# A change to a kernel

A Trainium2 kernel in Tile. Each change is traced through the code before it is run; then its result is given, and at the end why.

## The inputs

The reference program's inputs, by name, type and shape:

~~~text
L0_attn_x: float32 [4, 2048, 512]
L0_attn_ln_g: float32 [512]
L0_attn_ln_b: float32 [512]
L0_attn_W_qkv: float32 [512, 1536]
L0_attn_b_qkv: float32 [1536]
L0_attn_W_gate: float32 [512, 512]
L0_attn_b_gate: float32 [512]
L0_attn_W_proj: float32 [512, 512]
L0_attn_b_proj: float32 [512]
L0_ffn_U1: float32 [512, 128]
L0_ffn_V1: float32 [128, 2048]
L0_ffn_b1: float32 [2048]
L0_ffn_U2: float32 [2048, 128]
L0_ffn_V2: float32 [128, 512]
L0_ffn_b2: float32 [512]
~~~

## The kernel

This version passes the check below.

~~~python
from contextlib import ExitStack
import concourse.bass as bass
import concourse.tile as tile
from concourse import mybir
from concourse._compat import with_exitstack
from concourse.masks import make_identity, make_upper_triangular
F32 = mybir.dt.float32
I32 = mybir.dt.int32
AF = mybir.ActivationFunctionType
ALU = mybir.AluOpType
AX = mybir.AxisListType
P = 128
EPS = 1e-5
@with_exitstack
def tile_linear_attention_block(
    ctx: ExitStack,
    tc: tile.TileContext,
    x: bass.AP,
    ln_g: bass.AP,
    ln_b: bass.AP,
    w_qkv: bass.AP,
    b_qkv: bass.AP,
    w_gate: bass.AP,
    b_gate: bass.AP,
    w_proj: bass.AP,
    b_proj: bass.AP,
    u1: bass.AP,
    v1: bass.AP,
    b1: bass.AP,
    u2: bass.AP,
    v2: bass.AP,
    b2: bass.AP,
    out: bass.AP,
):
    nc = tc.nc
    B, T, D = x.shape
    DH = 32
    H = D // DH
    NK = D // P
    HG = P // DH
    FF = v1.shape[1]
    NF = FF // P
    R = u1.shape[1]
    NJ = 4
    NP = 2
    BT = NP * P
    NC = B * T // P
    SEQ = T // P
    assert D == 512 and R == P and T % (NJ * P) == 0
    xf = x.flatten_outer_dims()
    of = out.flatten_outer_dims()
    const = ctx.enter_context(tc.tile_pool(name="const", bufs=1))
    xp = ctx.enter_context(tc.tile_pool(name="xp", bufs=12))
    work = ctx.enter_context(tc.tile_pool(name="work", bufs=1))
    psum = ctx.enter_context(tc.tile_pool(name="psum", bufs=1, space=bass.MemoryType.PSUM))
    dram = ctx.enter_context(tc.tile_pool(name="dram", bufs=1, space=bass.MemoryType.DRAM))
    def bank(name):
        return psum.tile([P, 512], F32, tag="bank", bufs=6, name=name)
    x_of = {}
    def load_x(c):
        t = xp.tile([P, D], F32, tag="x", name=f"x_{c}")
        nc.sync.dma_start(t, xf[bass.ts(c, P), :])
        x_of[c] = t
    def columns(src, n, name, queue):
        t = const.tile([P, n], F32, tag=name, name=name)
        queue.dma_start(t, src.rearrange("(k p) -> p k", p=P))
        return t
    def weights(src, name):
        k, n = src.shape[0] // P, src.shape[1]
        t = const.tile([P, k, n], F32, tag=name, name=name)
        step = max(1, k // 4)
        pieces = []
        for c in range(0, k, step):
            pieces.append(
                lambda c=c: nc.sync.dma_start(
                    t[:, c : c + step, :],
                    src[c * P : (c + step) * P, :].rearrange("(k p) n -> p k n", p=P),
                )
            )
        return t, pieces
    def load(pieces):
        for piece in pieces:
            piece()
    def row(src, tag, bufs, name, queue):
        t = work.tile([1, D], F32, tag=tag, bufs=bufs, name=name)
        queue.dma_start(t, src.unsqueeze(0))
        return t
    load_x(0)
    bg_one = row(b_gate, "a", 4, "bg_one", nc.scalar)
    bp_one = row(b_proj, "oT", 1, "bp_one", nc.scalar)
    b2_one = row(b2, "back", 1, "b2_one", nc.scalar)
    b_col = columns(ln_b, NK, "b_col", nc.scalar)
    g_col = columns(ln_g, NK, "g_col", nc.scalar)
    B11, B21, B22, T4, T1, T2, T3 = range(7)
    B12 = T3
    NH = NK // 2
    wgv = const.tile([P, 7, NH, D], F32, tag="wgv", name="wgv")
    wqk = const.tile([P, 7, NH, D], F32, tag="wqk", name="wqk")
    def load_half(t, slot, src, half, col):
        for k in range(NH):
            at = (half * NH + k) * P
            nc.sync.dma_start(t[:, slot, k, :], src[at : at + P, col : col + D])
    load_half(wgv, B11, w_gate, 0, 0)
    load_half(wgv, B21, w_gate, 1, 0)
    for c in range(1, NJ):
        load_x(c)
    load_half(wgv, B12, w_qkv, 0, 2 * D)
    load_half(wgv, B22, w_qkv, 1, 2 * D)
    load_half(wqk, B11, w_qkv, 0, 0)
    load_half(wqk, B21, w_qkv, 1, 0)
    bqkv_one = [row(b_qkv[bass.ts(n, D)], "a", 4, f"bqkv_one_{n}", nc.sync) for n in range(3)]
    load_half(wqk, B12, w_qkv, 0, D)
    load_half(wqk, B22, w_qkv, 1, D)
    for c in range(NJ, 2 * NJ):
        load_x(c)
    wp, pieces = weights(w_proj, "wp")
    load(pieces)
    b1_col = columns(b1, NF, "b1_col", nc.sync)
    u1_sb, pieces = weights(u1, "u1_sb")
    load(pieces)
    v1_sb, pieces = weights(v1, "v1_sb")
    load(pieces)
    u2_sb, pieces = weights(u2, "u2_sb")
    load(pieces)
    v2_sb, pieces = weights(v2, "v2_sb")
    load(pieces)
    def rows(t, slots):
        return [t[:, slot, k, :] for slot in slots for k in range(NH)]
    rows_of = [rows(wqk, (B11, B21)), rows(wqk, (B12, B22)), rows(wgv, (B12, B22))]
    rows_gate = rows(wgv, (B11, B21))
    ident = const.tile([P, P], F32, tag="ident", name="ident")
    make_identity(nc, ident)
    causal = const.tile([P, P], F32, tag="causal", name="causal")
    make_upper_triangular(nc, causal, val=1.0, diag=True)
    keep = const.tile([P, NK, P + 1], F32, tag="keep", name="keep")
    nc.gpsimd.memset(keep, 1.0)
    nc.gpsimd.memset(keep[:, :, 0:1], 0.0)
    eps_col = const.tile([P, 1], F32, tag="eps_col", name="eps_col")
    nc.gpsimd.memset(eps_col, EPS)
    first_root = const.tile([P, 1], F32, tag="first_root", name="first_root")
    nc.scalar.activation(first_root, eps_col, AF.Sqrt)
    def new_moments(name):
        return work.tile([P, NJ, nc.vector.BN_AGGR_DIM], F32, tag="mv", bufs=5, name=name)
    def moments(src, mv, j):
        st = work.tile([P, nc.vector.BN_STATS_DIM], F32, tag="st", bufs=3, name="st")
        nc.vector.bn_stats(st, src)
        nc.vector.bn_aggr(mv[:, j, :], st)
    def inverse_root(v, tag, name):
        n = v.shape[-1]
        sd = work.tile([P, 2 * NJ], F32, tag="sd", bufs=2, name=f"sd_{name}")[:, 0:n]
        nc.scalar.activation(sd, v, AF.Sqrt)
        rs = work.tile([P, 2 * NJ], F32, tag=tag, bufs=5, name=f"{tag}_{name}")[:, 0:n]
        nc.vector.reciprocal(rs, sd)
        return rs
    def inverse_root_by_steps(v, tag, name):
        n = v.shape[-1]
        rs = work.tile([P, 2 * NJ], F32, tag=tag, bufs=5, name=f"{tag}_{name}")[:, 0:n]
        nc.gpsimd.tensor_scalar(
            rs.bitcast(I32), v.bitcast(I32), -0.5, float(0x5F3759DF), ALU.mult, ALU.add
        )
        t = work.tile([P, 2 * NJ], F32, tag="newton_t", name=f"newton_t_{name}")[:, 0:n]
        for _ in range(3):
            nc.gpsimd.tensor_mul(t, rs, rs)
            nc.gpsimd.tensor_mul(t, t, v)
            nc.gpsimd.tensor_scalar(t, t, -0.5, 1.5, ALU.mult, ALU.add)
            nc.gpsimd.tensor_mul(rs, rs, t)
        return rs
    def variances(n, name):
        return work.tile([P, 2 * NJ], F32, tag="newton_v", bufs=2, name=f"v_{name}")[:, 0:n]
    def normalizer(mean, rs, name, engine):
        n = rs.shape[-1]
        shift = work.tile([P, NJ], F32, tag="shift", bufs=6, name=f"shift_{name}")[:, 0:n]
        engine.tensor_mul(shift, mean, rs)
        engine.tensor_scalar_mul(shift, shift, -1.0)
        return rs, shift
    def normalized(src, norm, j, name):
        t = work.tile([P, D], F32, tag="xn", bufs=2, name=name)
        rs, shift = norm
        nc.scalar.activation(
            t, src, AF.Identity, scale=rs[:, j : j + 1], bias=shift[:, j : j + 1]
        )
        return t
    def features_first(src, name):
        ps = bank(name)
        for k in range(NK):
            nc.tensor.transpose(ps[:, bass.ts(k, P)], src[:, bass.ts(k, P)], ident)
        return ps.rearrange("p (g t) -> p g t", t=P)
    NQ = P // DH
    def blocks(src, name):
        st = work.tile([P, NQ, NK, DH], F32, tag="blocks", bufs=3, name=f"blocks_{name}")
        nc.vector.transpose(
            st.rearrange("p j k t -> p k j t"), src.rearrange("p (k j m) -> p k j m", k=NK, m=DH)
        )
        return st
    back = []
    def transfers_back():
        while back:
            back.pop(0)()
    def turned_in_quarters(src, to, name):
        st = blocks(src, name)
        dr = dram.tile([P, NQ, P], F32, tag="dr", bufs=6, name=f"dr_{name}")
        nc.sync.dma_start(dr, st.rearrange("p j k t -> p j (k t)"))
        transfers_back()
        def read():
            for i in range(NQ):
                nc.sync.dma_start(
                    to[:, i].rearrange("p k t -> p (k t)"),
                    dr[i * DH : (i + 1) * DH].rearrange("m j f -> j m f"),
                )
        back.append(read)
    features = []
    def features_back():
        while features:
            features.pop(0)()
    def turned(src, new_tile, name):
        st = blocks(src, name)
        dr = dram.tile([DH, NQ, NK, NQ, DH], F32, tag="drn", bufs=2, name=f"drn_{name}")
        for i in range(NQ):
            nc.sync.dma_start(
                dr[:, :, :, i, :].rearrange("m j k t -> m (j k) t"),
                st[i * DH : (i + 1) * DH].rearrange("m j k t -> m (j k) t"),
            )
        features.append(
            lambda: nc.sync.dma_start(
                new_tile().rearrange("p k t -> p (k t)"),
                dr.rearrange("m j k i t -> j m (k i t)"),
            )
        )
    first_norm = {}
    def first_norm_factors(chunks, mv):
        n = len(chunks)
        at = slice(chunks[0] % NJ, chunks[-1] % NJ + 1)
        name = str(chunks[0])
        inverse, engine = inverse_root_by_steps, nc.gpsimd
        if chunks[0] < 2 * NJ:
            inverse, engine = inverse_root, nc.vector
        v = variances(2 * n, name)
        engine.tensor_scalar_add(v[:, 0:n], mv[:, at, 1], EPS)
        engine.tensor_scalar(v[:, n:], mv[:, at, 1], 1.0 + EPS, EPS * EPS, ALU.mult, ALU.add)
        rs = inverse(v, "rs_o", name)
        norm = normalizer(mv[:, at, 0], rs[:, n:], f"o{name}", engine)
        back = work.tile([P, NJ], F32, tag="unscale", bufs=2, name=f"unscale_{name}")[:, 0:n]
        engine.tensor_mul(back, rs[:, 0:n], rs[:, n:])
        engine.tensor_mul(back, back, v[:, n:])
        for n, c in enumerate(chunks):
            first_norm[c] = norm, n, back[:, n : n + 1]
    xlT_of = {}
    def normalize_chunk(c):
        norm, n, _ = first_norm[c]
        xl = normalized(x_of[c], norm, n, f"xl_{c}")
        def new_tile():
            if c not in xlT_of:
                xlT_of[c] = work.tile([P, NK, P], F32, tag="xlT", bufs=2, name=f"xlT_{c}")
            return xlT_of[c]
        if c >= NJ:
            return lambda: turned(xl, new_tile, f"xl_{c}")
        return lambda: nc.scalar.copy(new_tile(), features_first(xl, f"ps_xl_{c}"))
    def project(c, w, name):
        ps = bank(name)
        for k in range(NK):
            nc.tensor.matmul(
                ps, xlT_of[c][:, k, :], w[k], start=(k == 0), stop=(k == NK - 1)
            )
        return ps
    def temp(name):
        return work.tile([P, D], F32, tag="tmp", bufs=5, name=name)
    def gate_of(c):
        ps = project(c, rows_gate, f"ps_g_{c}")
        gate = new_gate(c)
        gate_input(c, gate, ps)
        return gate
    def new_gate(c):
        return work.tile([P, D], F32, tag="gate", bufs=2, name=f"gate_{c}")
    def gate_input(c, gate, product):
        nc.vector.scalar_tensor_tensor(gate, product, first_norm[c][2], bg_row, ALU.mult, ALU.add)
    def sigmoid_of(c, gate):
        total = work.tile([P, 1], F32, tag="total", bufs=NJ, name=f"total_{c}")
        nc.scalar.activation(gate, gate, AF.Sigmoid, accum_out=total)
        rg = work.tile([P, 1], F32, tag="rg", bufs=NJ, name=f"rg_{c}")
        return total, rg
    def gate_factor(total, rg):
        nc.vector.tensor_scalar(rg, total, 1.0 / D, EPS, ALU.mult, ALU.add)
        nc.vector.reciprocal(rg, rg)
    def combinations(c):
        a, b = xlT_of[c], xlT_of[c + 1]
        s = work.tile([P, 4, NH, P], F32, tag="combos", name=f"combos_{c}")
        lo, hi = slice(0, NH), slice(NH, NK)
        nc.gpsimd.tensor_add(s[:, 0], b[:, lo], b[:, hi])
        nc.gpsimd.tensor_sub(s[:, 1], s[:, 0], a[:, lo])
        nc.gpsimd.tensor_sub(s[:, 2], a[:, lo], b[:, lo])
        nc.gpsimd.tensor_sub(s[:, 3], a[:, hi], s[:, 1])
        return s
    def half_product(ps, stationary, w, slot, more=False):
        for k in range(NH):
            nc.tensor.matmul(
                ps,
                stationary[:, k, :],
                w[:, slot, k, :],
                start=(k == 0 and not more),
                stop=(k == NH - 1),
                skip_group_check=True,
            )
    def gates_and_values(c, s, meanwhile):
        a, b = xlT_of[c], xlT_of[c + 1]
        lo, hi = slice(0, NH), slice(NH, NK)
        ps1 = bank(f"ps_g_{c}")
        half_product(ps1, a[:, lo], wgv, B11)
        t1 = temp(f"g1_{c}")
        nc.scalar.copy(t1, ps1)
        ps2 = bank(f"ps_gu_{c}")
        half_product(ps2, s[:, 1], wgv, T2)
        u2 = temp(f"gu2_{c}")
        nc.vector.tensor_add(u2, ps2, t1)
        ps5 = bank(f"ps_g_{c + 1}")
        half_product(ps5, s[:, 2], wgv, T3)
        u3 = temp(f"gu3_{c}")
        nc.vector.tensor_add(u3, ps5, u2)
        meanwhile()
        half_product(ps1, a[:, hi], wgv, B21, more=True)
        g0 = new_gate(c)
        gate_input(c, g0, ps1)
        done = [sigmoid_of(c, g0)]
        half_product(ps5, b[:, hi], wgv, T4, more=True)
        g1 = new_gate(c + 1)
        nc.vector.tensor_add(g1, ps5, u2)
        gate_input(c + 1, g1, g1)
        done.append(sigmoid_of(c + 1, g1))
        loaded = work.tile([P, 1], F32, tag="loaded", name=f"loaded_{c}")
        nc.scalar.activation(loaded, eps_col, AF.Gelu_apprx_tanh)
        ps3 = bank(f"ps_gt_{c}")
        half_product(ps3, s[:, 0], wgv, T1)
        t5 = temp(f"g5_{c}")
        nc.vector.tensor_add(t5, ps3, bqkv_row[:, 2 * D : 3 * D])
        v0 = new_values(c)
        nc.gpsimd.tensor_add(v0, u2, t5)
        ps4 = bank(f"ps_v_{c}")
        half_product(ps4, s[:, 3], wgv, B22)
        v1 = new_values(c + 1)
        nc.gpsimd.tensor_add(v1, u3, t5)
        nc.vector.tensor_add(v0, ps4, v0)
        for n, g in enumerate((g0, g1)):
            gate_factor(*done[n])
            gates[c + n] = g, done[n][1]
        values[c], values[c + 1] = v0, v1
    def queries_and_keys(c, s, meanwhile):
        a, b = xlT_of[c], xlT_of[c + 1]
        bq, bkq = bqkv_row[:, 0:D], bqkv_row[:, D : 2 * D]
        def half(ps, stationary, slot, more=False):
            half_product(ps, stationary, wqk, slot, more)
        def square(c, n, t):
            gate, rg = gates[c]
            nc.vector.scalar_tensor_tensor(t, t, 0.0, gate, ALU.max, ALU.mult)
            if n == 0:
                nc.scalar.activation(t, t, AF.Square, scale=rg)
                nc.scalar.activation(t, t, AF.Identity, bias=eps_col)
                return t
            sq = work.tile([P, D], F32, tag="k", bufs=3, name=f"k_{c}")
            nc.scalar.activation(sq, t, AF.Square, scale=rg)
            return sq
        ps1 = bank(f"ps_q_{c}")
        half(ps1, a[:, 0:NH], B11)
        t1 = temp(f"t1_{c}")
        nc.vector.tensor_add(t1, ps1, bq)
        ps2 = bank(f"ps_u2_{c}")
        half(ps2, s[:, 1], T2)
        u2 = temp(f"u2_{c}")
        nc.vector.tensor_add(u2, ps2, t1)
        half(ps1, a[:, NH:NK], B21, more=True)
        nc.vector.tensor_add(t1, ps1, bq)
        q0 = square(c, 0, t1)
        ps3 = bank(f"ps_t5_{c}")
        half(ps3, s[:, 0], T1)
        t5 = temp(f"t5_{c}")
        nc.vector.tensor_add(t5, ps3, bkq)
        u4 = temp(f"u4_{c}")
        nc.gpsimd.tensor_add(u4, u2, t5)
        qT0 = turn_queries(c, q0)
        ps5 = bank(f"ps_q_{c + 1}")
        half(ps5, s[:, 2], T3)
        u3 = temp(f"u3_{c}")
        nc.vector.tensor_add(u3, ps5, u2)
        meanwhile()
        ps4 = bank(f"ps_k_{c}")
        half(ps4, s[:, 3], B22)
        nc.vector.tensor_add(u4, ps4, u4)
        k0 = square(c, 1, u4)
        nc.gpsimd.tensor_add(u3, u3, t5)
        half(ps5, b[:, NH:NK], T4, more=True)
        kq0 = turn_keys(c, k0)
        nc.vector.tensor_add(u2, ps5, u2)
        q1 = square(c + 1, 0, u2)
        k1 = square(c + 1, 1, u3)
        transfers_back()
        def second():
            qT1 = turn_queries(c + 1, q1)
            kq1 = turn_keys(c + 1, k1)
            pairs[c + 1] = k1, qT1, kq1
        pairs[c] = k0, qT0, kq0
        return second
    def values_of(c):
        ps = project(c, rows_of[2], f"ps_v_{c}")
        values[c] = v = new_values(c)
        nc.vector.tensor_add(v, ps, bqkv_row[:, 2 * D : 3 * D])
    def new_values(c):
        return work.tile([P, D], F32, tag="v", bufs=3, name=f"v_{c}")
    state = {"S": None, "sums": None, "bank": None}
    def turn_queries(c, q):
        qT = work.tile([P, NQ, NK, DH], F32, tag="qT", bufs=3, name=f"qT_{c}")
        turned_in_quarters(q, qT, f"q_{c}")
        return qT
    def turn_keys(c, k):
        t = work.tile([P, NQ, NK, DH], F32, tag="kq", bufs=2, name=f"kq_{c}")
        turned_in_quarters(k, t, f"k_{c}")
        nc.gpsimd.tensor_scalar_add(k, k, EPS)
        return t
    def new_keys(c):
        kT = work.tile([P, NK, P + 1], F32, tag="kT", bufs=2, name=f"kT_{c}")
        if c % SEQ == 0:
            nc.gpsimd.memset(kT[:, :, 0:1], 0.0)
        else:
            nc.gpsimd.tensor_copy(kT[:, :, 0:1], state["sums"][:, :, P : P + 1])
        return kT
    def keys_of(kT, kq):
        nc.scalar.activation(
            kT[:, :, 1 : P + 1].rearrange("p k (i t) -> p k i t", t=DH),
            kq.rearrange("p i k t -> p k i t"),
            AF.Identity,
            bias=eps_col,
        )
    def sums_of(c, kT, qT):
        sums = work.tile([P, NK, P + 1], F32, tag="sums", name=f"sums_{c}")
        flat = "p g t -> p (g t)"
        nc.vector.tensor_tensor_scan(
            sums.rearrange(flat),
            keep.rearrange(flat),
            kT.rearrange(flat),
            0.0,
            ALU.mult,
            ALU.add,
        )
        state["sums"] = sums
        qs = work.tile([P, NK, P], F32, tag="qsum", name=f"qsum_{c}")
        nc.gpsimd.tensor_mul(
            qs.rearrange("p k (i t) -> p k i t", t=DH),
            qT.rearrange("p i k t -> p k i t"),
            sums[:, :, 1 : P + 1].rearrange("p k (i t) -> p k i t", t=DH),
        )
        return qs
    def scores_of(c, qT, kT):
        ps = [bank(f"ps_a_{c}_{r}") for r in range(HG)]
        for g in range(NK):
            for r in range(HG):
                rows = slice(r * DH, (r + 1) * DH)
                nc.tensor.matmul(
                    ps[r][:, bass.ts(g, P)],
                    kT[rows, g, 1 : P + 1],
                    qT[rows, :, g, :],
                    start=True,
                    stop=True,
                )
        scores = []
        for r in range(HG):
            a = work.tile([P, NK, P], F32, tag="a", bufs=4, name=f"a_{c}_{r}")
            nc.vector.tensor_tensor(
                a,
                ps[r].rearrange("p (g t) -> p g t", t=P),
                causal.unsqueeze(1).to_broadcast([P, NK, P]),
                ALU.mult,
            )
            scores.append(a)
        return scores
    def inverse_denominators(c, qs):
        back = work.tile([P, NK, P], F32, tag="back", name=f"back_{c}")
        nc.vector.transpose(back.rearrange("p g t -> p (g t)"), qs.rearrange("p g t -> p (g t)"))
        den = work.tile([P, H], F32, tag="den", bufs=2, name=f"den_{c}")
        nc.vector.reduce_sum(den, back.rearrange("p g (r d) -> p (g r) d", d=DH), axis=AX.X)
        nc.vector.tensor_scalar_add(den, den, EPS)
        nc.vector.reciprocal(den, den)
        inv = work.tile([P, NK, P], F32, tag="back", name=f"inv_{c}")
        nc.vector.transpose(
            inv.rearrange("p g t -> p (g t)"), den.unsqueeze(2).to_broadcast([P, H, DH])
        )
        return inv
    def weighted(c, scores, qT, k, v, inv):
        S = state["S"]
        first = c % SEQ == 0
        num = bank(f"ps_n_{c}")
        if not first:
            for g in range(NK):
                for r in range(HG):
                    rows = slice(r * DH, (r + 1) * DH)
                    nc.tensor.matmul(
                        num[rows, bass.ts(g, P)],
                        S[rows, g, :],
                        qT[rows, :, g, :],
                        start=(g == 0),
                        stop=False,
                        skip_group_check=True,
                    )
        for g in range(NK):
            for r in range(HG):
                h = g * HG + r
                nc.tensor.matmul(
                    num[r * DH : (r + 1) * DH, bass.ts(g, P)],
                    v[:, h * DH : (h + 1) * DH],
                    scores[r][:, g, :],
                    start=first and g == 0,
                    stop=True,
                    skip_group_check=True,
                )
        oT = work.tile([P, NK, P], F32, tag="oT", name=f"oT_{c}")
        nc.vector.tensor_tensor(oT, num.rearrange("p (g t) -> p g t", t=P), inv, ALU.mult)
        if c % SEQ != SEQ - 1:
            if first:
                state["bank"] = psum.tile([P, 512], F32, tag="S", name=f"ps_S_{c}")
            for g in range(NK):
                for r in range(HG):
                    h = slice((g * HG + r) * DH, (g * HG + r + 1) * DH)
                    nc.tensor.matmul(
                        state["bank"][r * DH : (r + 1) * DH, bass.ts(g, DH)],
                        k[:, h],
                        v[:, h],
                        start=first and g == 0,
                        stop=True,
                        skip_group_check=True,
                    )
            new = work.tile([P, NK, DH], F32, tag="S", bufs=2, name=f"S_{c}")
            nc.vector.tensor_copy(
                new, state["bank"][:, 0 : NK * DH].rearrange("p (g e) -> p g e", e=DH)
            )
            state["S"] = new
        return oT
    def project_out(c, oT, mv):
        ps = bank(f"ps_p_{c}")
        for g in range(NK):
            nc.tensor.matmul(ps, oT[:, g, :], wp[:, g, :], start=(g == 0), stop=(g == NK - 1))
        xt = x_of[c]
        nc.vector.tensor_add(xt, ps, xt)
        moments(xt, mv, c % NJ)
    x2T_of = {}
    def second_norm(chunks, mv):
        at = slice(chunks[0] % NJ, chunks[-1] % NJ + 1)
        name = str(chunks[0])
        v = variances(len(chunks), f"f{name}")
        nc.gpsimd.tensor_scalar_add(v, mv[:, at, 1], EPS)
        rs = inverse_root_by_steps(v, "rs_f", name)
        norm = normalizer(mv[:, at, 0], rs, f"f{name}", nc.gpsimd)
        def normalize(n, c):
            b, j = divmod(c, NP)
            if b not in x2T_of:
                x2T_of[b] = work.tile([P, NP, NQ, NK, DH], F32, tag="x2T", name=f"x2T_{b}")
            xt = x_of[c]
            x2 = normalized(xt, norm, n, f"x2_{c}")
            nc.gpsimd.tensor_add(xt, xt, b2_row)
            to = x2T_of[b][:, j]
            if c < NC - 1:
                turned_in_quarters(x2, to, f"x2_{c}")
                return None
            return lambda: nc.scalar.copy(
                to.rearrange("p i k t -> p k i t"),
                features_first(x2, f"ps_x2_{c}").rearrange("p k (i t) -> p k i t", t=DH),
            )
        return [lambda n=n, c=c: normalize(n, c) for n, c in enumerate(chunks)]
    def feed_forward(b):
        x2T = x2T_of.pop(b)
        held = {"h": {}}
        def down():
            ps = bank(f"ps_P_{b}")[:, 0:BT]
            for k in range(NK):
                nc.tensor.matmul(
                    ps,
                    u1_sb[:, k, :],
                    x2T[:, :, :, k, :].rearrange("p j i t -> p (j i) t"),
                    start=(k == 0),
                    stop=(k == NK - 1),
                )
            if b < NC // NP - 1:
                held["p"] = work.tile([P, BT], F32, tag="pT", name=f"pT_{b}")
            else:
                held["p"] = temp(f"pT_{b}")[:, 0:BT]
            nc.vector.tensor_copy(held["p"], ps)
        def hidden(f):
            ps = bank(f"ps_h_{b}_{f}")[:, 0:BT]
            nc.tensor.matmul(ps, v1_sb[:, 0, bass.ts(f, P)], held["p"], start=True, stop=True)
            h = work.tile([P, BT], F32, tag="h", bufs=3, name=f"h_{b}_{f}")
            nc.scalar.activation(h, ps, AF.Gelu_apprx_tanh, bias=b1_col[:, f : f + 1])
            held["h"][f] = h
        def gather(f):
            nc.tensor.matmul(
                held["q"], u2_sb[:, f, :], held["h"].pop(f), start=(f == 0), stop=(f == NF - 1)
            )
        def both(f):
            if f < NF:
                hidden(f)
            if f == 2:
                held["q"] = psum.tile([P, 512], F32, tag="acc", name=f"ps_Q_{b}")[:, 0:BT]
            if f >= 2:
                gather(f - 2)
            if f == NF + 1:
                held["qs"] = work.tile([P, BT], F32, tag="pT", name=f"qs_{b}")
                nc.vector.tensor_copy(held["qs"], held["q"])
        def up(j):
            c = b * NP + j
            ps = bank(f"ps_u_{c}")
            nc.tensor.matmul(ps, held["qs"][:, bass.ts(j, P)], v2_sb[:, 0, :], start=True, stop=True)
            xt = x_of.pop(c)
            nc.vector.tensor_add(xt, ps, xt)
            nc.sync.dma_start(of[bass.ts(c, P), :], xt)
        return (
            [down]
            + [lambda f=f: both(f) for f in range(NF + 2)]
            + [lambda j=j: up(j) for j in range(NP)]
        )
    rest = []
    def pump(n):
        for _ in range(min(n, len(rest))):
            rest.pop(0)()
    ones = keep[:, 0, 1 : P + 1]
    bg_row = const.tile([P, D], F32, tag="bg_row", name="bg_row")
    bqkv_row = const.tile([P, 3 * D], F32, tag="bqkv_row", name="bqkv_row")
    bp_row = const.tile([P, D], F32, tag="bp_row", name="bp_row")
    b2_row = const.tile([P, D], F32, tag="b2_row", name="b2_row")
    def spread(to, one, name):
        ps = bank(name)
        nc.tensor.matmul(ps, ones[0:1, :], one, start=True, stop=True)
        return lambda: nc.scalar.copy(to, ps)
    offsets = {}
    def offset_terms(n):
        t = offsets[n] = temp(f"offset_{n}")
        nc.vector.tensor_scalar_mul(t, rows_of[n][0], b_col[:, 0:1])
        for k in range(1, NK):
            nc.vector.scalar_tensor_tensor(
                t, rows_of[n][k], b_col[:, k : k + 1], t, ALU.mult, ALU.add
            )
        nc.vector.tensor_add(t[0:1, :], t[0:1, :], bqkv_one[n])
    def gain_in_weights(n, engine):
        for k in range(NK):
            w, gain = rows_of[n][k], g_col[:, k : k + 1]
            if engine is nc.scalar:
                engine.activation(w, w, AF.Copy, scale=gain)
            else:
                engine.tensor_scalar_mul(w, w, gain)
    def offset_sum(n):
        cols = slice(n * D, (n + 1) * D)
        ps = bank(f"ps_b_{n}")
        nc.tensor.matmul(ps, ones, offsets.pop(n), start=True, stop=True)
        if n == 1:
            nc.vector.tensor_sub(bqkv_row[:, cols], ps, bqkv_row[:, 0:D])
        else:
            nc.scalar.copy(bqkv_row[:, cols], ps)
    ctx.enter_context(tc.manual_schedule())
    mv_first = mv_second = None
    gates, values = {}, {}
    pairs = {}
    keys = {}
    combos = {}
    waiting = []
    def combine(c):
        combos[c] = combinations(c)
    def first_moments(n):
        nonlocal mv_first
        if n >= NC:
            return
        if n % NJ == 0:
            mv_first = new_moments(f"mv_{n // NJ}")
        moments(x_of[n], mv_first, n % NJ)
        if n % NJ == NJ - 1:
            first_norm_factors(range(n + 1 - NJ, n + 1), mv_first)
    def new_keys_in_step(c):
        kT = new_keys(c)
        keys_of(kT, pairs[c][2])
        keys[c] = kT, None
    def sums_and_products(c):
        if c not in keys:
            new_keys_in_step(c)
        kT = keys[c][0]
        keys[c] = kT, sums_of(c, kT, pairs[c][1])
    def scores_in_step(e):
        return scores_of(e, pairs[e][1], keys[e][0])
    def denominators_in_step(e):
        nc.gpsimd.tensor_add(x_of[e], x_of[e], bp_row)
        return inverse_denominators(e, keys[e][1])
    def rest_of_attention(e, scores, inv):
        return weighted(e, scores, pairs[e][1], pairs[e][0], values.pop(e), inv)
    def project_in_step(e, oT):
        nonlocal mv_second
        if e % NJ == 0:
            mv_second = new_moments(f"mv2_{e // NJ}")
        project_out(e, oT, mv_second)
    def nothing():
        pass
    def normalize_pair(c):
        if c < NC:
            return [normalize_chunk(n) for n in (c, c + 1)]
        return []
    def difference(w, to, engine):
        one, other = {T1: (B12, B11), T2: (B22, T1), T3: (B22, B12), T4: (B21, T2)}[to]
        engine.tensor_sub(w[:, to], w[:, one], w[:, other])
    early = work.tile([P, NP, NQ, NK, DH], F32, tag="x2T", name="xlT_early")
    for j in range(NP):
        xlT_of[2 + j] = early[:, j].rearrange("p i k t -> p (i k t)").rearrange(
            "p (k t) -> p k t", t=P
        )
    def sigmoids(chunks, inputs):
        done = [sigmoid_of(c, gate) for c, gate in zip(chunks, inputs)]
        for c, gate, (total, rg) in zip(chunks, inputs, done):
            gate_factor(total, rg)
            gates[c] = gate, rg
    mv = new_moments("mv_0")
    moments(x_of[0], mv, 0)
    first_norm_factors([0], mv)
    spread(bg_row, bg_one, "ps_bg")()
    spread(bp_row, bp_one, "ps_bp")()
    b2_spread = spread(b2_row, b2_one, "ps_b2")
    normalize_chunk(0)()
    for c in range(1, NJ):
        moments(x_of[c], mv, c)
    first_norm_factors(range(1, NJ), mv)
    turn_xl = normalize_chunk(1)
    offset_terms(2)
    g0 = gate_of(0)
    turn_xl()
    offset_terms(0)
    turn_xl = [normalize_chunk(c) for c in (2, 3)]
    g1 = gate_of(1)
    b2_spread()
    gain_in_weights(2, nc.scalar)
    for turn in turn_xl:
        turn()
    offset_sum(2)
    gain_in_weights(0, nc.scalar)
    combine(0)
    offset_terms(1)
    gain_in_weights(1, nc.vector)
    difference(wqk, T1, nc.vector)
    difference(wqk, T2, nc.vector)
    values_of(0)
    offset_sum(0)
    values_of(1)
    difference(wqk, T3, nc.gpsimd)
    difference(wqk, T4, nc.gpsimd)
    offset_sum(1)
    sigmoids((0, 1), (g0, g1))
    def moments_meanwhile():
        first_moments(NJ)
        first_moments(NJ + 1)
    second = queries_and_keys(0, combos.pop(0), moments_meanwhile)
    combine(2)
    second()
    transfers_back()
    g2 = gate_of(2)
    first_moments(NJ + 2)
    first_moments(NJ + 3)
    turn_xl = normalize_pair(NJ)
    g3 = gate_of(3)
    sums_and_products(0)
    sigmoids((2, 3), (g2, g3))
    values_of(2)
    scores = scores_in_step(0)
    new_keys_in_step(1)
    for n in (8, 9):
        load_x(n)
    held = {}
    def denominators_meanwhile():
        held["inv"] = denominators_in_step(0)
    second = queries_and_keys(2, combos.pop(2), denominators_meanwhile)
    oT = rest_of_attention(0, scores, held["inv"])
    sums_and_products(1)
    for turn in turn_xl:
        turn()
    scores = scores_in_step(1)
    features_back()
    inv = denominators_in_step(1)
    new_keys_in_step(2)
    values_of(3)
    for to in (T1, T2, T4, T3):
        difference(wgv, to, nc.gpsimd)
    project_in_step(0, oT)
    oT = rest_of_attention(1, scores, inv)
    sums_and_products(2)
    scores = scores_in_step(2)
    second()
    transfers_back()
    project_in_step(1, oT)
    combine(NJ)
    inv = denominators_in_step(2)
    waiting += second_norm([0, 1], mv_second)
    oT = rest_of_attention(2, scores, inv)
    for n in (8, 9):
        first_moments(n)
    for c in range(NJ, NC, 2):
        e = c - 1
        for n in (c + 6, c + 7):
            if n < NC:
                load_x(n)
        held = {}
        def denominators():
            held["inv"] = denominators_in_step(e)
        later = c == NJ
        gates_and_values(c, combos[c], nothing if later else denominators)
        if later:
            sums_and_products(e)
            while waiting:
                waiting.pop(0)()
            transfers_back()
            project_in_step(2, oT)
            turn_xl = normalize_pair(c + 2)
        scores = scores_in_step(e)
        second = queries_and_keys(c, combos.pop(c), denominators if later else nothing)
        rest += feed_forward((c - 4) // NP)
        pump(1)
        oT = rest_of_attention(e, scores, held["inv"])
        features_back()
        second()
        for n in (c + 6, c + 7):
            first_moments(n)
        pump(4)
        project_in_step(e, oT)
        transfers_back()
        if later:
            for turn in turn_xl:
                turn()
            features_back()
        sums_and_products(c)
        waiting += second_norm([e - 1, e], mv_second)
        pump(4)
        scores = scores_in_step(c)
        inv = denominators_in_step(c)
        pump(4)
        while waiting:
            waiting.pop(0)()
        transfers_back()
        oT = rest_of_attention(c, scores, inv)
        if c + 2 < NC:
            combine(c + 2)
        pump(6)
        project_in_step(c, oT)
        pump(len(rest))
        sums_and_products(c + 1)
        for turn in normalize_pair(c + 4):
            turn()
    e = NC - 1
    waiting += second_norm([e - 1], mv_second)
    rest += feed_forward(NC // NP - 2)
    pump(1)
    scores = scores_in_step(e)
    inv = denominators_in_step(e)
    pump(3)
    waiting.pop(0)()
    transfers_back()
    oT = rest_of_attention(e, scores, inv)
    pump(2)
    project_in_step(e, oT)
    norm = second_norm([e], mv_second)
    pump(7)
    turn = norm[0]()
    pump(5)
    turn()
    pump(len(rest) - NP)
    last = feed_forward(NC // NP - 1)
    last.pop(0)()
    pump(len(rest))
    rest += last
    pump(len(rest))
_INS = [
    "L0_attn_x",
    "L0_attn_ln_g",
    "L0_attn_ln_b",
    "L0_attn_W_qkv",
    "L0_attn_b_qkv",
    "L0_attn_W_gate",
    "L0_attn_b_gate",
    "L0_attn_W_proj",
    "L0_attn_b_proj",
    "L0_ffn_U1",
    "L0_ffn_V1",
    "L0_ffn_b1",
    "L0_ffn_U2",
    "L0_ffn_V2",
    "L0_ffn_b2",
]
_OUTS = [((4, 2048, 512), "float32")]
def kernel(**inputs):
    import numpy as _np
    import concourse.bacc as _bacc
    import concourse.tile as _tile
    from concourse import mybir as _mybir
    from concourse.bass_utils import run_bass_kernel_spmd as _run
    nc = _bacc.Bacc("TRN2", target_bir_lowering=False, num_devices=1)
    arrays, args = {}, []
    for name in _INS:
        a = _np.ascontiguousarray(inputs[name])
        arrays[f"in_{name}_dram"] = a
        args.append(
            nc.dram_tensor(
                f"in_{name}_dram", a.shape, _mybir.dt.from_np(a.dtype), kind="ExternalInput"
            ).ap()
        )
    for i, (shape, dtype) in enumerate(_OUTS):
        dt = _mybir.dt.from_np(_np.dtype(dtype))
        args.append(nc.dram_tensor(f"out_{i}_dram", shape, dt, kind="ExternalOutput").ap())
    with _tile.TileContext(nc) as tc:
        tile_linear_attention_block(tc, *args)
    r = _run(nc, [arrays], core_ids=[0])
    got = tuple(r.results[0][f"out_{i}_dram"] for i in range(len(_OUTS)))
    return got[0]
~~~

## The check

Each version is built for the chip and then run in the instruction-level simulator with its race detector on. The run must end, and the outputs must be finite and agree with the reference within bounds. A version can fail by a data race, a semaphore race, a deadlock, NaN or inf, wrong values, a read of memory that it has not written, or a refusal by the build. The simulator fills memory that was never written with NaN and refuses most reads of bytes that still belong to an earlier tile. Tile gives a tile its slot at its first write; tiles of one tag take their slots in the order in which the code first writes them, while other ready work may be reordered; a deadlock over slots is found when the kernel is built. The race detector takes semaphore waits and drains, with what follows from them, as order. Queue order serves between TensorE's matmuls and transposes, except in the row-tile case below; on another engine it does not order a compute instruction's write after an earlier compute instruction's read, whatever the distance. It also counts as data races, when nothing orders them, two engines on one PSUM bank and 32-partition quadrant, reads included; two matmuls from different row tiles of one tiling mode into one bank and quadrant; and two Pool instructions in which different Q7 cores both read or both write the same 16 partitions, the cores being counted from each operand's start partition. A wait on an engine's compute instruction covers its earlier compute instructions. Most reads of SBUF or PSUM bytes last written under another tensor's name are refused, padding included.

## Change 1, to the kernel above

~~~diff
--- before.py
+++ after.py
@@ -113,8 +113,12 @@
     load_half(wqk, B22, w_qkv, 1, D)
     for c in range(NJ, 2 * NJ):
         load_x(c)
-    wp, pieces = weights(w_proj, "wp")
-    load(pieces)
+    wp = const.tile([P, NK, D], F32, tag="wp", name="wp")
+    for g in range(NK):
+        halves = w_proj[bass.ts(g, P), :].rearrange("(two p) n -> two p n", two=2)
+        for half in range(2):
+            at = (half ^ (g % 2)) * (P // 2)
+            nc.sync.dma_start(wp[at : at + P // 2, g, :], halves[half])
     b1_col = columns(b1, NF, "b1_col", nc.sync)
     u1_sb, pieces = weights(u1, "u1_sb")
     load(pieces)
@@ -475,7 +479,15 @@
         den = work.tile([P, H], F32, tag="den", bufs=2, name=f"den_{c}")
         nc.vector.reduce_sum(den, back.rearrange("p g (r d) -> p (g r) d", d=DH), axis=AX.X)
         nc.vector.tensor_scalar_add(den, den, EPS)
-        nc.vector.reciprocal(den, den)
+        inverse = work.tile([P, H], F32, tag="inverse", bufs=2, name=f"inverse_{c}")
+        one, other = (
+            t.rearrange("p (two odd i) -> p two odd i", two=2, odd=2) for t in (den, inverse)
+        )
+        nc.vector.reciprocal(other[:, :, 0], one[:, :, 0])
+        lo, hi = slice(0, P // 2), slice(P // 2, P)
+        nc.vector.reciprocal(other[lo, :, 1], one[hi, :, 1])
+        nc.vector.reciprocal(other[hi, :, 1], one[lo, :, 1])
+        den = inverse
         inv = work.tile([P, NK, P], F32, tag="back", name=f"inv_{c}")
         nc.vector.transpose(
             inv.rearrange("p g t -> p (g t)"), den.unsqueeze(2).to_broadcast([P, H, DH])
@@ -484,16 +496,19 @@
     def weighted(c, scores, qT, k, v, inv):
         S = state["S"]
         first = c % SEQ == 0
-        num = bank(f"ps_n_{c}")
+        num = [bank(f"ps_n_{c}"), bank(f"ps_m_{c}")]
+        def place(g, r):
+            at = r ^ (g % 2 * 2)
+            return num[g % 2][at * DH : (at + 1) * DH, bass.ts(g // 2, P)]
         if not first:
             for g in range(NK):
                 for r in range(HG):
                     rows = slice(r * DH, (r + 1) * DH)
                     nc.tensor.matmul(
-                        num[rows, bass.ts(g, P)],
+                        place(g, r),
                         S[rows, g, :],
                         qT[rows, :, g, :],
-                        start=(g == 0),
+                        start=(g < 2),
                         stop=False,
                         skip_group_check=True,
                     )
@@ -501,15 +516,22 @@
             for r in range(HG):
                 h = g * HG + r
                 nc.tensor.matmul(
-                    num[r * DH : (r + 1) * DH, bass.ts(g, P)],
+                    place(g, r),
                     v[:, h * DH : (h + 1) * DH],
                     scores[r][:, g, :],
-                    start=first and g == 0,
+                    start=first and g < 2,
                     stop=True,
                     skip_group_check=True,
                 )
         oT = work.tile([P, NK, P], F32, tag="oT", name=f"oT_{c}")
-        nc.vector.tensor_tensor(oT, num.rearrange("p (g t) -> p g t", t=P), inv, ALU.mult)
+        for odd in range(2):
+            by_parity = "p (two odd) t -> p two odd t"
+            nc.vector.tensor_tensor(
+                oT.rearrange(by_parity, odd=2)[:, :, odd],
+                num[odd][:, 0 : 2 * P].rearrange("p (two t) -> p two t", t=P),
+                inv.rearrange(by_parity, odd=2)[:, :, odd],
+                ALU.mult,
+            )
         if c % SEQ != SEQ - 1:
             if first:
                 state["bank"] = psum.tile([P, 512], F32, tag="S", name=f"ps_S_{c}")
~~~

### Trace

1. The hunks, in order.
 - Hunk 1: `wp` becomes a direct `const` tile [128, 4, 512], tag "wp", filled by 8 sync DMAs of [64, 512]. The halves are swapped for odd g.
 - Hunk 2: `inverse_denominators` gains the tile `inverse` [128, 16], tag "inverse", bufs=2. One in-place reciprocal becomes three, two of which move between partition halves.
 - Hunk 3: `num` becomes two tiles of tag "bank" (6 slots). `place(g, r)` picks bank, quadrant and columns. The start flag becomes `g < 2`.
 - Hunk 4: the value matmuls use `place`, with start `first and g < 2`.
 - Hunk 5: the multiply into `oT` is split by parity of g.

2. Weights. `at = (half ^ (g % 2)) * (P // 2)`.
 - g=0: half 0 goes to partitions 0-63 and half 1 to 64-127.
 - g=1: half 0 (w_proj rows 128-191) goes to 64-127 and half 1 (rows 192-255) to 0-63.
 - g=2 is as g=0. g=3: rows 384-447 go to 64-127 and 448-511 to 0-63.
 
 `halves` is [2, 64, 512] and `halves[half]` is [64, 512], equal to `wp[at : at + P // 2, g, :]`. Every partition and every g is written once, under the name `wp`. The only reader is `project_out`, through `wp[:, g, :]`. The last dimension is contiguous and each destination takes its partitions from dim 0. The eight destinations are disjoint, so no order among them is needed. The old `weights` helper still serves u1, v1, u2 and v2.

3. Layout of the denominators. `qs` is [r*32+d, g, i*32+t]. The 32x32 block transpose gives `back[r*32+t, g, i*32+d]`, and the sum over d gives `den[r*32+t, g*4+i]`. Does the split `"p (two odd i)"`, with two=2, odd=2, i=4, follow g? Column g*4+i = two*8 + odd*4 + i, so g = 2*two + odd, and odd is the parity of g.
 - `other[:, :, 0]` inverts even g in place on all 128 partitions.
 - `other[lo, :, 1]` takes odd g from partitions 64-127, and `other[hi, :, 1]` takes it from 0-63.
 
 Head r of odd g therefore moves to quadrant r^2: 0 to 2, 1 to 3, 2 to 0, 3 to 1. The three writes cover 128 x 8, 64 x 8 and 64 x 8 elements, which is all of `inverse`. The later transpose reads no unwritten byte.

4. Are the shifted reciprocals legal? Each spans 64 partitions and starts at 0 or 64, with one SBUF input. The Trainium skill's VectorE page describes an instruction whose input start quadrant and output start quadrant are tracked separately, and its hang needs two SBUF tensor inputs in different quadrants. These have one, so none is the hazardous A. The [64, 2, 4] shapes agree on both sides.

5. Order around the new VectorE instructions.
 - `den` is written by `tensor_scalar_add` and read by three reciprocals. `inverse` is written by three and read by the transpose through `den = inverse`. All are tile accesses, so Tile emits the waits.
 - `den` and `inverse` are separate tiles, so no swap overwrites a value still to be read. An in-place exchange would have lost one half.
 - The slot of `inverse_c` returns two calls later, and its last reader, the transpose into `inv`, lies earlier in the code.
 - Tag "back" has one slot. `back_c` is last read by `reduce_sum`, before `inv_c` is first written, and `inv_c` is last read in `weighted` before the next `back`. The second parity multiply now ends that life, still ahead of the next denominators.

6. Placement in PSUM. `at = r ^ (g % 2 * 2)`, bank g % 2, columns (g // 2)*128.
 - g=0: bank 0, quadrants 0,1,2,3, columns 0-127.
 - g=1: bank 1, quadrants 2,3,0,1, columns 0-127.
 - g=2: bank 0, columns 128-255.
 - g=3: bank 1, quadrants 2,3,0,1, columns 128-255.
 
 Each (bank, quadrant, column block) belongs to one head. The read `num[odd][:, 0 : 2 * P]` covers exactly what was written.

7. Start flags, chunk with state (c % 16 != 0). Does a later start destroy a partial sum? The matmul at g=0, r clears bank 0, quadrant r. At g=1, r it clears bank 1, quadrant r^2. Each of the eight regions is cleared once, before anything of this tile lies there. g=2 and g=3 then find clear bits in columns 128-255 and overwrite, and the value matmuls add onto set bits. In a first chunk the value loop does the clearing with `first and g < 2`, and nothing follows it with start. With the old `g == 0`, bank 1 would never have been cleared; `g < 2` closes that.

8. Row tiles. The state matmuls use row tile r (`S[rows, g, :]`, `qT[rows, :, g, :]`). Do two row tiles of one mode reach one bank and quadrant? In bank 0, quadrant q is written only by row tile q, for g=0 and g=2. In bank 1, quadrant q is written only by row tile q^2, for g=1 and g=3. The assignment is one to one in each bank. Tile position (32r, 32(r^2)) is an ordinary 32x32 position, since the row comes from the SBUF start and the column from the PSUM start. The value matmuls have K=128 and M=32, another tiling mode, and occupy all rows including the earlier row tile in that column strip; queue order therefore holds between the two loops. Nothing is left of this suspicion.

9. Slots of tag "bank". 6 + "S" + "acc" = 8 banks. `weighted` may now hold two. Is any other bank tile live across it?
 - The four `ps_a` tiles are last read by the causal multiplies inside `scores_of`.
 - In `queries_and_keys`, `ps1` and `ps5` cross `meanwhile`, but that runs only moments or denominators, which take no bank. All are read before it returns.
 - In `gates_and_values`, `ps1` and `ps5` likewise cross only denominators.
 - `held["q"]` sits in tag "acc".
 - `down`, `hidden` and `up` read their banks at once.
 
 So at most two are held there, and every earlier release precedes in the code. No slot cycle forms.

10. The parity multiply. `oT.rearrange(...)[:, :, odd]` is [128, 2, 128] with step 256 in g. `num[odd]` as [128, 2, 128] matches, and so does `inv`. There is one PSUM input and one SBUF input at partition 0. All of oT is written, g = 0,2 then 1,3. VectorE reads bank 0 after its last TensorE write, and later PE work goes to other tiles, hence other banks.

11. End to end for odd g: oT partitions 0-63 carry heads r=2,3 (features g*128+64..127), `inv` there carries the denominators of r=2,3 by step 3, and `wp` there carries w_proj rows g*128+64..127 by step 2. Partitions 64-127 carry r=0,1 with rows g*128..63. The contraction over partitions is a consistent permutation, so the product is unchanged.

12. Space, because the kernel looks full (FF taken as 2048, 32-byte padding).
 - const: wgv+wqk 57344; wp, u1, v1, u2, v2 28672; small columns 128; ident, causal, keep, eps, first_root 3168; rows 12288. Sum 101600.
 - xp: 24576.
 - work: a, oT, back 12288; small statistics 928; xn 4096; blocks 6144; unscale 64; xlT 4096; tmp 10240; gate 4096; total, rg 256; combos 4096; loaded 32; k, v, qT 18432; kq 4096; kT 4160; sums 2080; qsum 2048; den 128; S 1024; x2T 4096; pT 1024; h 3072. Sum 86496.
 
 The total is 212672, and `inverse` adds 2 x 64 = 128, giving 212800 against about 208 KiB. It fits, with little to spare. Any small builder reservation is not printed, so a refusal for space remains a modest risk.

13. Weighing. The permutation agrees in all four places (weights, denominators, PSUM quadrants, multiply). The riskiest new access is the second bank crossed by row tiles, closed by `at = r ^ (g % 2 * 2)` being one to one per bank and by `start=(g < 2)`. What remains is the thin SBUF margin and the legality of the shifted reciprocals, neither of which shows a fault. The forecast is a pass.

Verdict before the run: it passes the check (chance of passing: 85 in 100).

### Result

The version passed the check. It also gave the right result on a Trainium2 chip.

## Why change 1 passed

A near version failed with a data race:

~~~text
PsumBankConflict: PSUM bank conflict (core 0): PE WRITE(ps_n_1_719) and the earlier PE WRITE(ps_n_1_719) both use PSUM bank 1, partitions 64-95, and nothing orders them: the earlier instruction is PE instruction #153 and engine PE is only synchronized with PE instructions through #139. PSUM collision: two Tensor Engine matmuls from different row tiles (stationary operands at SBUF partitions 64 and 0, tiling mode 32x32) write the same PSUM bank quadrant (partitions 64-95 and 64-95) without ordering. The PE array runs different row tiles of one tiling mode concurrently; on trn2 this is NRT error 1004 (PSUM_COLLISION) at 4 or more fp32 columns per matmul and silently wrong sums at 1-2 columns.
[cut]
~~~

From that version to this one (the hunks that bear on the fault; 2 others are left out):

~~~diff
--- before.py
+++ after.py
@@ -485,8 +497,8 @@
         S = state["S"]
         first = c % SEQ == 0
-        num = bank(f"ps_n_{c}")
+        num = [bank(f"ps_n_{c}"), bank(f"ps_m_{c}")]
         def place(g, r):
             at = r ^ (g % 2 * 2)
-            return num[at * DH : (at + 1) * DH, bass.ts(g, P)]
+            return num[g % 2][at * DH : (at + 1) * DH, bass.ts(g // 2, P)]
         if not first:
             for g in range(NK):
@@ -497,5 +509,5 @@
                         S[rows, g, :],
                         qT[rows, :, g, :],
-                        start=(g == 0),
+                        start=(g < 2),
                         stop=False,
                         skip_group_check=True,
@@ -508,20 +520,15 @@
                     v[:, h * DH : (h + 1) * DH],
                     scores[r][:, g, :],
-                    start=first and g == 0,
+                    start=first and g < 2,
                     stop=True,
                     skip_group_check=True,
                 )
         oT = work.tile([P, NK, P], F32, tag="oT", name=f"oT_{c}")
-        by_parity = "p (g two t) -> p g two t"
-        ps = num.rearrange(by_parity, two=2, t=P)
-        for odd, to, at in (
-            (0, slice(0, P), slice(0, P)),
-            (1, slice(0, P // 2), slice(P // 2, P)),
-            (1, slice(P // 2, P), slice(0, P // 2)),
-        ):
+        for odd in range(2):
+            by_parity = "p (two odd) t -> p two odd t"
             nc.vector.tensor_tensor(
-                oT.rearrange("p (g two) t -> p g two t", two=2)[to, :, odd],
-                ps[at, :, odd],
-                inv.rearrange("p (g two) t -> p g two t", two=2)[to, :, odd],
+                oT.rearrange(by_parity, odd=2)[:, :, odd],
+                num[odd][:, 0 : 2 * P].rearrange("p (two t) -> p two t", t=P),
+                inv.rearrange(by_parity, odd=2)[:, :, odd],
                 ALU.mult,
             )
~~~

The easiest place to break is the state loop in `weighted`. Its operands `S[rows, g, :]` and `qT[rows, :, g, :]` put head r in row tile r, while `at = r ^ (g % 2 * 2)` sends odd g to quadrant r^2.

The near version used that `at` with a single bank, `num[at * DH : (at + 1) * DH, bass.ts(g, P)]`. Partitions 64-95 were then written by r=2 at g=0 (stationary at SBUF 64) and by r=0 at g=1 (stationary at 0). The message names these partitions and starts, on `ps_n_1`; chunk 1 is the first to run the state loop.

Here `num[g % 2]` separates the parities. In bank 0 quadrant q belongs to row tile q, in bank 1 to row tile q^2, so no quadrant meets two row tiles. `start=(g < 2)`, and `first and g < 2` in a first chunk, clear each of the eight bank-quadrant regions once, before its sums begin.

The deciding rule is in the message and in the Trainium skill's PSUM page: two row tiles of one tiling mode may not write one bank and quadrant without ordering, disjoint columns included. The kernel before the change used `num[rows, bass.ts(g, P)]`, which kept row tile r in quadrant r.

The trace in hindsight. The forecast was right. Step 8 decided it, with step 7 for the flags.

Step 1 is false in "Hunk 5": the diff has four hunks, and the multiply into `oT` is in the fourth with the value matmuls. Step 11 miswrites a range in "rows g*128..63": the rows are g*128 to g*128+63. Neither slip bears on the verdict.

Step 9 is false in "`ps1` and `ps5` cross `meanwhile`" for `queries_and_keys`: `ps1` is last read before `ps5` is written, so only `ps5` crosses. Step 10 is false in "other tiles, hence other banks": tag "bank" has six slots, so a later tile can take the same bank, once the earlier tile is released.

Step 12's sum recounts to 212800 bytes of about 208 KiB, with FF as 2048. The build settles the space doubt. The chip run, with the right result, settles the shifted reciprocals for this kernel.

To carry over. When a change sends outputs of 32-row matmuls to other PSUM quadrants, list for each bank and quadrant which row tiles write it, over all loop trips. Disjoint columns do not help; if outputs are split over two banks, check that each bank's first matmul per quadrant has start set.
